# A change to a kernel

A Trainium2 kernel in raw Bass. Each change is traced through the code before it is run; then its result is given, and at the end why.

## The inputs

From the reference program:

~~~python
kernel_name = 'mk_prb_d1_jaxref_r4_78d7f6'
_drawn_inputs = setup_inputs
def setup_inputs(seed: int=0):
    np.random.seed(seed)
    _w = jnp.asarray
    def _L0_attn_setup():
        import jax, jax.numpy as jnp
        import numpy as np
        D_MODEL = 256
        D_STATE = 16
        D_CONV = 4
        EXPAND = 2
        D_INNER = D_MODEL * EXPAND
        B_SZ = 2
        SEQ = 1024
        key = jax.random.key(seed)
        ks = jax.random.split(key, 11)
        rn = lambda i, shape, scale=1.0: jax.random.normal(ks[i], shape, jnp.float32) * scale
        return {'x': rn(0, (B_SZ, SEQ, D_MODEL)), 'W_in': rn(1, (D_MODEL, D_INNER), D_MODEL ** (-0.5)), 'b_in': rn(2, (D_INNER,), 0.01), 'conv_w': rn(3, (D_INNER, 1, D_CONV), 0.1), 'conv_b': rn(4, (D_INNER,), 0.01), 'A': rn(5, (D_STATE, D_STATE), 0.1), 'Bp': rn(6, (D_STATE,)), 'Cp': rn(7, (D_STATE,)), 'Dp': rn(8, (1,)), 'W_out': rn(9, (D_INNER, D_MODEL), D_INNER ** (-0.5)), 'b_out': rn(10, (D_MODEL,), 0.01)}
    _L0_attn_in = _L0_attn_setup()
    def _L0_ffn_setup():
        import jax, jax.numpy as jnp
        import numpy as np
        NUM_HEADS = 16
        TOP_K = 2
        key = jax.random.key(seed)
        ks = jax.random.split(key, 5)
        B, S, D, E = (4, 512, 256, 8)
        scale = 0.02
        return {'x': jax.random.normal(ks[0], (B, S, D), dtype=jnp.float32), 'W_qkv': jax.random.normal(ks[1], (D, 3 * D), dtype=jnp.float32) * scale, 'b_qkv': jnp.zeros((3 * D,), dtype=jnp.float32), 'W_gate': jax.random.normal(ks[2], (D, E), dtype=jnp.float32) * scale, 'b_gate': jnp.zeros((E,), dtype=jnp.float32), 'W_experts': jax.random.normal(ks[3], (E, D, D), dtype=jnp.float32) * scale, 'b_experts': jnp.zeros((E, D), dtype=jnp.float32)}
    _L0_ffn_in = _L0_ffn_setup()
    _d = {'L0_attn_x': _L0_attn_in['x'], 'L0_attn_W_in': _L0_attn_in['W_in'], 'L0_attn_b_in': _L0_attn_in['b_in'], 'L0_attn_conv_w': _L0_attn_in['conv_w'], 'L0_attn_conv_b': _L0_attn_in['conv_b'], 'L0_attn_A': _L0_attn_in['A'], 'L0_attn_Bp': _L0_attn_in['Bp'], 'L0_attn_Cp': _L0_attn_in['Cp'], 'L0_attn_Dp': _L0_attn_in['Dp'], 'L0_attn_W_out': _L0_attn_in['W_out'], 'L0_attn_b_out': _L0_attn_in['b_out'], 'L0_ffn_W_qkv': _L0_ffn_in['W_qkv'], 'L0_ffn_b_qkv': _L0_ffn_in['b_qkv'], 'L0_ffn_W_gate': _L0_ffn_in['W_gate'], 'L0_ffn_b_gate': _L0_ffn_in['b_gate'], 'L0_ffn_W_experts': _L0_ffn_in['W_experts'], 'L0_ffn_b_experts': _L0_ffn_in['b_experts']}
    _x0 = _d['L0_attn_x']
    _d['L0_attn_x'] = jax.random.normal(jax.random.fold_in(jax.random.key(seed), 1), (8, 512, 256), dtype=_x0.dtype)
    del _x0
    return _d
def setup_inputs(seed=0):
    import zlib
    import numpy as np
    out = dict(_drawn_inputs(seed))
    spreads = {'L0_ffn_b_qkv': (0.0, 0.1),
     'L0_ffn_b_gate': (0.0, 0.273),
     'L0_ffn_b_experts': (0.0, 0.361)}
    factors = {'L0_attn_b_in': 8.0, 'L0_attn_b_out': 6.082, 'L0_ffn_W_qkv': 4.433}
    for name, (base, spread) in spreads.items():
        noise = np.random.default_rng([zlib.crc32(name.encode()), seed]).standard_normal(out[name].shape)
        drawn = base * np.exp(spread * noise) if base else spread * noise
        out[name] = jnp.asarray(drawn.astype(out[name].dtype))
    for name, factor in factors.items():
        out[name] = (out[name] * factor).astype(out[name].dtype)
    return out
~~~

## The kernel

This version passes the check below. Parts that the changes do not touch are left out, as marked.

~~~python
from collections import namedtuple
from contextlib import ExitStack
import concourse.bass as bass
from concourse import mybir
F32 = mybir.dt.float32
F32R = mybir.dt.float32r
I32 = mybir.dt.int32
ALU = mybir.AluOpType
ACT = mybir.ActivationFunctionType
AX = mybir.AxisListType
NB = 8
NG = 4 * NB
STEPS = 8 * NG
LAG = 11
END = STEPS + LAG + 7
NP = 3
NM = 2
NPAIR = NB // 2
NT = 23
NTILES = NPAIR * NT
BLOCKS = (1, 1, 1, 2)
W_QK, W_VG, W_E0, W_E1, W_IN, W_OUT, W_E2, W_E3 = range(8)
# ... lines 23 to 38 left out
def plan():
# ... lines 40 to 132 left out
    units, n, item, uses, frees, held = {}, 0, 0, [0] * 3, [0] * 3, [None] * 3
    used, free = [-9] * 3, [-9] * 3
    for t, row in steps.items():
        units[t] = []
        for k, (kind, b, i) in enumerate(row):
# ... lines 138 to 143 left out
            if kind == "E":
                free[bank] = u.read + 1
            elif kind == "Z":
                free[bank] = END if i == 0 else t
                if i == 1:
                    free[units[t][-1].bank] = t
            item += 2 * (kind == "O")
            held[bank] = u
            units[t].append(u)
# ... lines 153 to 159 stand in the diff
        ("y1", "DVE", 9, 5), ("k1", "DVE", 9, 5), ("t", "POOL", 10, 5), ("c", "POOL", 10, 5), ("h0", "POOL", 10, 5),
        ("h1", "POOL", 10, 5), ("l", "DVE", 11, 6)]
ON = {name: on for name, on, _, _ in GATE}
TILES = [(2 * (n // NT) + 1, n % NT) for n in range(NTILES)]
def tile(kind, n):
    return UNIT[kind, *TILES[n]]
def ranked(p):
    return UNIT["R", 2 * p + 1, 0].read
def gate_at(t, engine):
    for b in range(NB):
        for name, on, *late in GATE:
            if on == engine and UNIT["V", b, 3].t + 1 + late[b == NB - 1] == t:
                yield b, name
def early(t):
    return AT[t - 1][-1:] if t - 1 in AT else []
def late(t):
# ... lines 176 to 191 stand in the diff
            return ctx.enter_context(nc.sbuf_tensor(name, shape, dt))
        def sem(name):
            return ctx.enter_context(nc.semaphore(name))
        def F(ap):
            return ap.bitcast(F32)
# ... lines 197 to 199 left out
        TB = ctx.enter_context(nc.psum_tensor("TB", [128, 2, 512], F32))
        qst = sb("qst", [128, 3, 2, 512], F32R)
        kst = sb("kst", [128, 3, 2, 512], F32R)
# ... lines 203 to 217 left out
        qkh = sb("qkh", [128, 2, 512], F32R)
        qkl = sb("qkl", [128, 2, 512], F32R)
# ... lines 220 to 232 left out
        V = sb("V", [128, 2, 4, 16, 17])
        acc = sb("acc", [128, 3, 4, 256])
# ... lines 235 to 237 left out
        ys = sb("ys", [128, 2, 512])
# ... lines 239 to 262 left out
        ysb = sb("ysb", [128, 3, 256])
# ... lines 264 to 271 left out
        ex = sb("ex", [1, 2, NT])
        exi = sb("exi", [1, NT], I32)
        k128 = sb("k128", [128, 8])
        lower = sb("lower", [128, 8, 8])
        nth = sb("nth", [1, NT])
# ... lines 277 to 283 stand in the diff
        braw = tiny[32:42, 2, 0:256]
        bhi = halves[32:42, 0, :]
        blo = halves[32:42, 1, :]
        srs = th[0:5, :]
        am = ot[0:16, 128:160].rearrange("p (a c) -> p a c", a=2)
# ... lines 289 to 295 stand in the diff
        xln = xl[:, :].rearrange("p (a c) -> p a c", a=4)
        zh = xh[:, :].rearrange("p (a c) -> p a c", a=2)
        zl = xl[:, :].rearrange("p (a c) -> p a c", a=2)
        s_w = [sem(f"w_in{i}") for i in range(8)]
        s_c = [sem(f"const_in{i}") for i in range(8)]
# ... lines 301 to 316 stand in the diff
        s_free = [sem(f"bank_free{i}") for i in range(3)]
        s_hi = [sem(f"w_hi{i}") for i in range(8)]
        s_ex, s_mh, s_ot = sem("exp_done"), sem("max_hi"), sem("ot_copied")
        s_xgh = sem("x_rows_hi")
        s_xTh, s_V, s_qkh, s_zh = sem("xT_hi"), sem("V_copied"), sem("qk_hi"), sem("z_hi")
        s_th, s_yh, s_xh, s_mc = sem("tanh_done"), sem("y_hi"), sem("x_hi"), sem("mt_filled")
        s_pm0, s_Rh, s_bh = sem("decay_done"), sem("R_hi"), sem("b_hi")
        s_lo = [sem(f"w_lo{i}") for i in range(8)]
        s_init = sem("vector_init")
        s_mx = sem("max_done")
        s_bn, s_ag, s_ve, s_xn = sem("bn_done"), sem("aggr_done"), sem("var_done"), sem("xn_done")
        s_cv, s_y, s_rc = sem("conv_taps"), sem("y_done"), sem("recip_done")
        s_pos = sem("places")
        s_kv, s_kp, s_Rl = sem("krylov_copied"), sem("kernel_row"), sem("R_lo")
        s_bw, s_bl = sem("bias_products"), sem("b_lo")
        s_tri, s_num = sem("rank_consts"), sem("numbers")
        s_id, s_pc, s_pad, s_rs = sem("identity"), sem("pool_consts"), sem("pads"), sem("rstd_done")
        s_hp, s_wr = sem("half_power"), sem("ranks")
        s_xl, s_yl, s_mt, s_ad = sem("x_lo"), sem("y_lo"), sem("mt_added"), sem("att_added")
        s_gate = {"DVE": sem("gate_vector"), "POOL": sem("gate_pool"), "ACT": sem("gate_scalar")}
        def kp_rows(w):
            return w.rearrange("(k p) n -> p k n", p=128)
        stages = [
            (Pt[:, 0, :, :], wqk, wqkh[:, :, :], wqkl[:, :, :], 1.0),
            (Pt[:, 1, :, :].rearrange("p a c -> p (a c)")[:, 0:528].rearrange("p (k n) -> p k n", k=2), wvg,
             wvh[:, :, :], wvl[:, :, :], 1.0),
            (Bt[:, 0:2, :], wexp[:, 0:512], weh[:, :, 0:512], wel[:, :, 0:512], 1.0),
            (Bt[:, 2:4, :], wexp[:, 512:1024], weh[:, :, 512:1024], wel[:, :, 512:1024], 1.0),
            (Pt[:, 2, :, :], win, winh[:, :, :], winl[:, :, :], 1.0),
            (raw4[:, :, :], wout, wouth[:, :, :], woutl[:, :, :], 0.5),
            (raw2[:, :, :], wexp[:, 1024:1536], weh[:, :, 1024:1536], wel[:, :, 1024:1536], 1.0),
            (raw3[:, :, :], wexp[:, 1536:2048], weh[:, :, 1536:2048], wel[:, :, 1536:2048], 1.0),
# ... lines 349 to 355 stand in the diff
        def full(kind, b, i):
            u = UNIT[kind, b, i]
            return s_full[u.bank], u.use
        def freed(kind, b, i):
            u = UNIT[kind, b, i]
            return s_free[u.bank], u.frees
        def bank_read(u):
            return (s_mc, u.item + 2) if u.kind == "O" else (s_free[u.bank], u.frees)
# ... lines 364 to 370 stand in the diff
            return s_x[b % 3], 16 * (b // 3 if b % 3 == 0 else b // 3 + 1)
        PLACES = ("more", "tiles", "prior", "first", "rank", "mine", "place", "placei", "end", "over", "expert", "last",
                  "exi")
        def placed(p, name):
            return s_pos, len(PLACES) * p + PLACES.index(name) + 1
        def picks(b, k):
# ... lines 377 to 398 stand in the diff
            which = []
            def three(P, pairs, start=True, stop=True):
# ... lines 401 to 406 left out
            def unit(u):
# ... lines 408 to 410 left out
                if u.kind == "X":
                    e.wait_ge(s_mx, 8 * i + 8)
                    if i == 0:
                        e.wait_ge(s_init, 5)
# ... lines 415 to 434 left out
                elif u.kind == "Q":
                    half, w = divmod(i, 2)
# ... lines 437 to 480 left out
                elif u.kind == "M":
                    n = NT * (b // 2) + i
                    e.wait_ge(*freed("E", b, i))
# ... lines 484 to 494 left out
                elif u.kind == "O":
                    half, a2 = divmod(i, 2)
                    if a2 == 0:
                        e.wait_ge(s_yl, 4 * b + 2 * half + 2)
                        if half == 0:
                            e.wait_ge(*freed("C", b, 0))
                            if b == 0:
                                e.wait_ge(s_be, 48)
                                e.wait_ge(s_lo[W_OUT], 4)
                    for a in (2 * a2, 2 * a2 + 1):
                        o = P[:, 256 * (a % 2):256 * (a % 2) + 256]
                        ts = slice(128 * a, 128 * a + 128)
                        if half == 0:
                            e.matmul(o, cT[:, ts], be[:, :], start=True, stop=False)
                        ins = three(o, [((yh[:, 2 * half + k, ts], yl[:, 2 * half + k, ts]),
# ... lines 510 to 516 stand in the diff
                elif u.kind == "B":
                    if i == 0:
# ... lines 519 to 536 left out
            def score(t):
                g, a, jj = t // 8, t % 8 // 2, t % 2
                if t:
# ... lines 540 to 547 stand in the diff
                                   start=True, stop=True)
                ins.then_inc(s_S, 1)
            def turned(t):
# ... lines 551 to 553 left out
                else:
                    e.wait_ge(s_kp, 1)
# ... lines 556 to 562 left out
            def values(m):
                g, a = m // 4, m % 4
                e.wait_ge(s_ex, 2 * m + 2)
                if a == 0:
                    if g:
                        e.wait_ge(s_ot, g)
                    else:
                        e.wait_ge(s_init, 1)
# ... lines 571 to 573 left out
                for j in range(4):
                    ins = e.matmul(OB[32 * j:32 * j + 17, :], V[:, g // 4 % 2, a, 4 * (g % 4) + j, :],
                                   Pt[:, (2 * m + j % 2) % NP, j // 2, :], start=(a == 0), stop=(a == 3))
                ins.then_inc(s_PV, 1)
            def idle_turns(n):
                for _ in range(n):
# ... lines 580 to 589 stand in the diff
                if LAG <= t < STEPS + LAG:
                    turned(t - LAG)
# ... lines 592 to 594 left out
                for u in AT[t]:
                    unit(u)
# ... lines 597 to 608 stand in the diff
                stg, src, hi, lo, sc = stages[w]
                e.wait_ge(s_w[w], 16)
                e.activation(hi, stg, ACT.Copy, scale=sc).then_inc(s_hi[w], 1)
            def mt_copy(item, P):
                if item >= NM:
                    e.wait_ge(s_mt, item - NM + 1)
                return e.copy(mt[:, item % NM, :], P)
            def unit(u):
# ... lines 617 to 620 left out
                if u.kind == "X":
                    if i:
                        e.wait_ge(*max_rows(i - 1))
                    e.copy(mh[:, :], P[0:16, 0:128]).then_inc(s_mh, 1)
                elif u.kind == "T":
                    e.copy(xTh[:, i, :], P[:, :]).then_inc(s_xTh, 1)
                elif u.kind == "V":
                    if b >= 2 and i == 0:
                        e.wait_ge(s_PV, 16 * (b - 1))
                    e.copy(V[:, b % 2, i, :, 0:16], P[:, 0:256].rearrange("p (h d) -> p h d", h=16)).then_inc(s_V, 1)
                elif u.kind == "Q":
                    half, w = divmod(i, 2)
                    g = 4 * b + 2 * half
                    if w == 0:
# ... lines 635 to 641 stand in the diff
                    e.activation(qkh[:, w, :], P[:, :], ACT.Identity, bias=bq[:, m:m + 1]).then_inc(s_qkh, 1)
                elif u.kind == "Z":
                    e.wait_ge(*full("Z", b, 0))
                    for f in range(2):
                        e.copy(zh[:, f, :], FB[UNIT["Z", b, f].bank][:, :]).then_inc(s_zh, 1)
                elif u.kind == "Y":
# ... lines 648 to 650 left out
                    e.copy(uc[:, :], P[:, :]).then_inc(s_free[u.bank], 1)
                elif u.kind == "C":
                    if b:
                        e.wait_ge(*full("O", b - 1, 1))
                    e.copy(cT[:, :], P[0:72, :]).then_inc(s_free[u.bank], 1)
                elif u.kind == "E":
                    n = NT * (b // 2) + i
                    if n >= 2:
                        e.wait_ge(*full("M", *TILES[n - 2]))
                    e.copy(xgh[:, n % 2, :], P[:, 0:256]).then_inc(s_xgh, 1)
# ... lines 661 to 669 stand in the diff
                    for k in range(2):
                        mt_copy(u.item + k, P[:, 256 * k:256 * k + 256]).then_inc(s_mc, 1)
                elif u.kind == "B":
# ... lines 673 to 675 left out
                    e.copy(Bt[:, i, :], P[:, :]).then_inc(s_free[u.bank], 1)
            def tanh(b, d):
# ... lines 678 to 683 left out
                e.activation(th[:, :], ys[:, d % 2, :], ACT.Tanh, scale=0.5).then_inc(s_th, 1)
            def y_hi(b, d):
                e.wait_ge(s_y, 4 * b + d + 1)
                if b:
                    e.wait_ge(*full("O", b - 1, d // 2 * 2 + 1))
                elif d == 0:
                    e.wait_ge(*full("B", 0, 3))
                    e.wait_ge(s_lo[W_E2], 1)
                    e.wait_ge(s_lo[W_E3], 1)
                e.copy(yh[:, d, :], th[:, :]).then_inc(s_yh, 1)
            def x_hi(b, a):
# ... lines 695 to 697 left out
                e.copy(xhn[:, a, :], xn[:, a, :]).then_inc(s_xh, 1)
            def krylov(s):
                P = TB[:, s % 2, :]
                m = 1 << s
                e.wait_ge(s_kx, s + 1)
                if s < 8:
                    e.copy(Pm[:, (s + 1) % 2, :], P[0:16, 256:288]).then_inc(s_kv, 1)
                e.copy(V0[:, m:2 * m], P[0:16, 0:m]).then_inc(s_kv, 1)
            def at_start(t):
# ... lines 707 to 713 stand in the diff
                elif t == 4:
                    split(W_IN)
                elif t == 3:
                    split(W_E2)
                elif t == 5:
                    split(W_E3)
                elif t == 8:
                    e.wait_ge(s_br, 48)
                    e.copy(bhi, braw).then_inc(s_bh, 1)
# ... lines 723 to 726 left out
            e.dma_start(stages[W_QK][0], kp_rows(wqk)).then_inc(s_w[W_QK], 16)
            for i in (C_CP, C_DP):
                e.dma_start(*small[i]).then_inc(s_c[i], 16)
            e.dma_start(stages[W_VG][0], kp_rows(wvg)).then_inc(s_w[W_VG], 16)
            e.wait_ge(s_c[C_A], 16)
# ... lines 732 to 738 stand in the diff
                for u in early(t):
                    unit(u)
                T = t - LAG
                if 0 <= T < STEPS:
                    e.wait_ge(s_ST, T + 1)
                    if T >= NP:
                        e.wait_ge(s_PV, (T - NP) // 2 + 1)
                    else:
                        e.wait_ge(s_lo[(W_QK, W_VG, W_IN)[T]], 1)
                    e.activation(Pt[:, T % NP, :, :], TB[:, :, :], ACT.Exp, scale=0.25).then_inc(s_ex, 1)
                g, rest = divmod(t - LAG - 8, 8)
                if rest == 0 and 0 <= g < NG:
# ... lines 751 to 753 left out
                    else:
                        e.wait_ge(*full("G", 0, 0))
                        e.wait_ge(s_kr, 1)
# ... lines 757 to 759 left out
                    e.copy(ot[:, :], OB[:, :]).then_inc(s_ot, 1)
                for u in late(t):
                    unit(u)
                    if t == -1:
                        if (u.kind, u.i) == ("T", 1):
# ... lines 765 to 774 stand in the diff
                                         bias=dpc[:, :]).then_inc(s_kp, 1)
# ... lines 776 to 779 left out
                for b in range(NB):
# ... lines 781 to 787 left out
        def _(e):
            def split(w):
                stg, src, hi, lo, sc = stages[w]
# ... lines 791 to 795 left out
                else:
                    e.tensor_tensor(lo, stg, F(hi), ALU.subtract).then_inc(s_lo[w], 1)
# ... lines 798 to 817 left out
            def unit(u):
# ... lines 819 to 835 left out
                elif u.kind == "Q":
                    half, w = divmod(i, 2)
# ... lines 838 to 923 left out
            def gate(b, name):
# ... lines 925 to 929 left out
                src = 2 if name in ("x0", "q0") else 0
# ... lines 931 to 991 left out
            def at_start(t):
# ... lines 993 to 997 left out
                elif t == 2:
                    e.wait_ge(s_Rh, 1)
                    e.tensor_tensor(Rl[:, :], Rraw, F(Rh[:, :]), ALU.subtract).then_inc(s_Rl, 1)
                elif t == 4:
                    split(W_IN)
                elif t == 8:
                    e.wait_ge(s_bh, 1)
                    e.tensor_tensor(blo, braw, F(bhi), ALU.subtract).then_inc(s_bl, 1)
# ... lines 1006 to 1013 left out
            e.memset(OB[:, :], 0.0).then_inc(s_init, 1)
            e.memset(F(cst[:, :, :]), 0.0).then_inc(s_init, 1)
            e.memset(F(be[:, :]), 0.0).then_inc(s_init, 1)
            e.wait_ge(s_init, 2)
            e.memset(F(cst[:, :, 0:28]), 1.0).then_inc(s_init, 1)
# ... lines 1019 to 1032 stand in the diff
                    if t == tile("E", n).read + 1:
                        rows_lo(n)
                for u in early(t):
                    unit(u)
                for u in late(t):
                    unit(u)
                    if t == -1 and (u.kind, u.i) == ("T", 1):
# ... lines 1040 to 1058 left out
        def _(e):
# ... lines 1060 to 1080 left out
            def gate(b, name):
# ... lines 1082 to 1107 left out
                else:
                    if b == 0:
                        e.wait_ge(s_init, 4)
# ... lines 1111 to 1113 left out
            def split(w):
                stg, src, hi, lo, sc = stages[w]
                e.wait_ge(s_hi[w], 1)
                e.tensor_tensor(lo, stg, F(hi), ALU.subtract).then_inc(s_lo[w], 1)
            def unit(u):
                if u.kind == "O":
                    for k in range(2):
# ... lines 1121 to 1141 stand in the diff
                                         None).then_inc(s_sc, 16)
            def gather(n):
                p, j = divmod(n, NT)
                if j == 0:
                    e.wait_ge(s_sid, 16 * (p + 1))
                    e.wait_ge(s_xs, 16 * (2 * p + 2))
                if n >= 3:
# ... lines 1149 to 1170 stand in the diff
            e.affine_select(out=ident[:, :], in_=ident[:, :], compare_op=ALU.not_equal, fill=1.0, base=0,
                            pattern=[[-1, 128]], channel_multiplier=1).then_inc(s_id, 1)
            e.wait_ge(s_id, 2)
            e.memset(kp, 0.0).then_inc(s_id, 1)
            e.wait_ge(s_id, 3)
            for h in range(2):
                e.memset(F(kst[64 * h + 32:64 * h + 64, 0, :, :]), -1.0).then_inc(s_pad, 1)
# ... lines 1178 to 1182 left out
            for r in (1, 2):
                for h in range(2):
                    e.memset(F(kst[64 * h + 32:64 * h + 64, r, :, :]), -1.0).then_inc(s_pad, 1)
# ... lines 1186 to 1188 left out
            e.memset(V[:, :, :, :, 16:17], 1.0).then_inc(s_pc, 1)
# ... lines 1190 to 1193 left out
            e.wait_ge(s_tri, 3)
            e.affine_select(out=upper[:, :], in_=upper[:, :], compare_op=ALU.is_gt, fill=0.0, base=0, pattern=[[1, 128]],
# ... lines 1196 to 1215 stand in the diff
                        e.wait_ge(s_xh, 4 * b + a + 1)
                        e.tensor_tensor(xln[:, a, :], xn[:, a, :], F(xhn[:, a, :]), ALU.subtract).then_inc(s_xl, 1)
                for g in range(NG):
                    if t == UNIT["P", g // 4, g].read + 1:
# ... lines 1220 to 1231 left out
                for b, d in y_read(t - 7):
# ... lines 1233 to 1236 left out
                    e.tensor_tensor(yl[:, d, :], th[:, :], F(yh[:, d, :]), ALU.subtract).then_inc(s_yl, 1)
                for p in range(NPAIR):
# ... lines 1239 to 1241 left out
                        if t == ranked(p) + 2 + k // BLOCKS[p]:
                            scatter(p, k)
# ... lines 1244 to 1252 stand in the diff
                e.dma_start(*small[c]).then_inc(s_c[c], 16)
            def load_w(w):
                e.dma_start(stages[w][0], kp_rows(stages[w][1])).then_inc(s_w[w], 16)
            def load_x(b):
                e.dma_start(acc[:, b % 3, :, :], x[b].rearrange("(a p) d -> p a d", p=128)).then_inc(s_x[b % 3], 16)
            def stack(g):
                for h in range(2):
                    half_stack(e, g, h, s_st[g % 3])
            def max_row(g):
                e.wait_ge(*freed("X", g // 4, g))
                for h in range(2):
                    for k, m in enumerate((mh, ml)):
                        row = slice(64 * h + 48 + k, 64 * h + 49 + k)
                        e.dma_start(F(qst[row, g % 3, :, :]), F(m[8 * h:8 * h + 8, :])).then_inc(s_mr[g % 3], 16)
            for a in range(4):
                e.dma_start(acc[:, 0, a, :], x[0, 128 * a:128 * a + 128, :]).then_inc(s_x0[a], 16)
            for i in (C_BQ, C_BG, C_CW):
                load_const(i)
            load_w(W_E0)
            load_w(W_E1)
            e.dma_start(bwr[0:4, :], cwt).then_inc(s_bt, 16)
            e.dma_start(bwr[4:5, :], cb).then_inc(s_bt, 16)
# ... lines 1275 to 1288 stand in the diff
                if t == 3:
                    e.wait_ge(*freed("G", 0, 0))
                    e.wait_ge(s_kr, 1)
                    for k, shift in enumerate((0, 1, 2, 3, 3)):
                        e.dma_start(srs[k:k + 1, :], srow[:, shift:shift + 512]).then_inc(s_srs, 16)
                if t == 10:
                    e.wait_ge(s_bl, 1)
                    e.wait_ge(s_init, 3)
                    for part, src in ((slice(0, 10), bhi), (slice(10, 20), blo), (slice(20, 28), bhi[0:8, :])):
                        e.dma_start(F(be[part, :]), F(src)).then_inc(s_be, 16)
# ... lines 1299 to 1301 left out
                for b in range(NB):
                    if t == max(LN[b] + 5, 1 + b):
# ... lines 1304 to 1319 stand in the diff
                        e.wait_ge(s_sc, 256 * (p + 1))
                        e.dma_start(sid[:, p % 2, :, :],
                                    tab[128 * NT * p:128 * NT * p + 128 * NT, :].rearrange("(j p) w -> p j w", p=128)
                                    ).then_inc(s_sid, 16)
def kernel(**inputs):
# ... lines 1325 to 1333 left out
    lay = {
# ... lines 1335 to 1352 left out
        "wexp": t["L0_ffn_W_experts"].transpose(1, 0, 2).reshape(256, 2048),
        "bexp": t["L0_ffn_b_experts"],
    }
    nc = _bacc.Bacc("TRN2", target_bir_lowering=False, num_devices=1)
    arrays, args = {}, []
    for name, a in lay.items():
        a = _np.ascontiguousarray(a)
# ... lines 1360 to 1369 stand in the diff
~~~

## The check

Each version is built for the chip and then run in the instruction-level simulator with its race detector on. The run must end, and the outputs must be finite and agree with the reference within bounds. A version can fail by a data race, a semaphore race, a deadlock, NaN or inf, wrong values, a read of memory that it has not written, or a refusal by the build. The simulator fills memory that was never written with NaN and refuses most reads of bytes that still belong to an earlier tile. The race detector takes semaphore waits and drains, with what follows from them, as order. Queue order serves between TensorE's matmuls and transposes, except in the row-tile case below; on another engine it does not order a compute instruction's write after an earlier compute instruction's read, whatever the distance. It also counts as data races, when nothing orders them, two engines on one PSUM bank and 32-partition quadrant, reads included; two matmuls from different row tiles of one tiling mode into one bank and quadrant; and two Pool instructions in which different Q7 cores both read or both write the same 16 partitions, the cores being counted from each operand's start partition. A wait on an engine's compute instruction covers its earlier compute instructions. Most reads of SBUF or PSUM bytes last written under another tensor's name are refused, padding included.

## Change 1, to the kernel above

~~~diff
--- before.py
+++ after.py
@@ -153,7 +153,7 @@
     return units, xh, ln
 AT, XH, LN = plan()
 UNIT = {(u.kind, u.b, u.i): u for units in AT.values() for u in units}
-KRYLOV = {("T", 1): (6, 7), ("Q", 0): (8,)}
+KRYLOV = {("T", 1): (2, 3), ("Q", 0): (4,), ("Q", 1): (5,), ("V", 0): (6,), ("V", 1): (7,), ("V", 2): (8,)}
 GATE = [("m", "DVE", 0, 0), ("s", "POOL", 1, 0), ("e", "ACT", 2, 1), ("z", "DVE", 3, 2), ("r", "DVE", 3, 2),
         ("g", "POOL", 4, 2), ("x0", "DVE", 5, 3), ("q0", "DVE", 5, 3), ("w0", "POOL", 6, 3), ("y0", "DVE", 7, 4),
         ("k0", "DVE", 7, 4), ("d", "DVE", 7, 4), ("x1", "DVE", 7, 4), ("q1", "DVE", 7, 4), ("w1", "POOL", 8, 4),
@@ -176,16 +176,14 @@
     return AT[t][:-1] if t in AT else []
 def store_at(b):
     return max(UNIT["P", b, 4 * b + 3].read + 2, UNIT["O", b, 3].read + 3)
-def sums_at(t):
-    return [("S", b) for b in range(NB) if store_at(b) == t] + [("M", n) for n in range(NTILES)
-                                                                if tile("M", n).read + 2 == t]
-SUMS = {what: k + 1 for k, what in enumerate(w for t in range(END + 2) for w in sums_at(t))}
+def add_at(b, c):
+    return max([tile("M", NT * (b // 2) + NT - 1).read + 3] + [store_at(n) + 1 for n in (b, b ^ 1)]) + c
 def gate_count(b, name):
     mine = [n for n, on, _, _ in GATE if on == ON[name]]
     return b * len(mine) + mine.index(name) + 1
 def y_read(t):
     return [(u.b, u.i) for u in early(t) + late(t) if u.kind == "Y"]
-def program(nc, x, wqk, bqk, wvg, bv, bg, win, bin_, cw, cwt, cb, A, AT_, Bp, Cp, Dp, wout, bout, wexp, bexp, out, kd, rd, xs, tab):
+def program(nc, x, wqk, bqk, wvg, bv, bg, win, bin_, cw, cwt, cb, A, AT_, Bp, Cp, Dp, wout, bout, wexp, bexp, out, xs, tab, yb):
     ctx = ExitStack()
     with ctx:
         def sb(name, shape, dt=F32):
@@ -277,7 +275,7 @@
         sid = sb("sid", [128, 2, NT, 4], I32)
         idg = sb("idg", [128, 8, 2, 4], I32)
         cpc = sb("cpc", [16, 1])
-        dpc = sb("dpc", [1, 1])
+        dpc = sb("dpc", [128, 1])
         srow = tiny[0:1, 0:2, :].rearrange("p a c -> p (a c)")
         bwr = tiny[0:5, 2, :]
         binr = tiny[0:4, 3, :]
@@ -289,7 +287,7 @@
         Pm = ot[0:16, 192:256].rearrange("p (a c) -> p a c", a=2)
         V0 = th[0:16, :]
         W1 = ot[:, 0:192]
-        kp = ys[0:1, :, :].rearrange("p a c -> p (a c)")[:, 0:768]
+        kp = ysb[:, :, :].rearrange("p n c -> p (n c)")
         Rraw = ys[:, :, :].rearrange("p a c -> p (a c)")[:, 0:640]
         onesf = ot[:, 0:1]
         xhn = xh[:, :].rearrange("p (a c) -> p a c", a=4)
@@ -301,16 +299,17 @@
         s_x0 = [sem(f"x0_in{i}") for i in range(4)]
         s_x = [sem(f"x_in{i}") for i in range(3)]
         s_st = [sem(f"stack_in{i}") for i in range(3)]
-        s_st0 = sem("first_stack_in")
+        s_st0 = [sem(f"first_stack_in{i}") for i in range(2)]
         s_mr = [sem(f"max_rows_in{i}") for i in range(3)]
-        s_kd, s_rd, s_rr = sem("kd_out"), sem("rd_out"), sem("rraw_in")
+        s_rr = [sem(f"rraw_in{i}") for i in range(2)]
         s_bt, s_srs = sem("bias_rows_in"), sem("step_rows_in")
         s_br, s_be = sem("bias_raw_in"), sem("be_in")
-        s_xs, s_zero, s_tin = sem("x_rows_out"), sem("out_zeroed"), sem("places_out")
+        s_xs, s_tin, s_out = sem("x_rows_out"), sem("places_out"), sem("stored")
         s_sid = sem("places_in")
         s_sc = sem("places_scattered")
         s_xg = [sem(f"x_rows_in{i}") for i in range(3)]
-        s_sum = sem("summed")
+        s_ys = [sem(f"y_rows_out{i}") for i in range(3)]
+        s_sum = [sem(f"summed{b}") for b in range(NB)]
         s_S, s_ST, s_PV = sem("S_done"), sem("ST_done"), sem("PV_done")
         s_full = [sem(f"bank_full{i}") for i in range(3)]
         s_kx, s_kr = sem("krylov_mm"), sem("response_mm")
@@ -349,7 +348,7 @@
         ]
         small = [
             (am[:, 0, :], A), (am[:, 1, :], AT_), (V0[:, 0:1], Bp.rearrange("(p o) -> p o", o=1)),
-            (cpc[:, :], Cp.rearrange("(p o) -> p o", o=1)), (dpc[:, :], Dp.rearrange("(p o) -> p o", o=1)),
+            (cpc[:, :], Cp.rearrange("(p o) -> p o", o=1)), (dpc[:, :], bass.AP(Dp.tensor, 0, [[0, 128], [1, 1]])),
             (bq[:, :], bqk), (bgb[:, :], bg), (cwc[:, :, :], cw),
         ]
         C_A, C_AT, C_BP, C_CP, C_DP, C_BQ, C_BG, C_CW = range(8)
@@ -364,7 +363,7 @@
         def gate_done(b, name):
             return s_gate[ON[name]], gate_count(b, name)
         def stacked(g):
-            return s_st[g % 3], 192 * (g // 3 + 1) - 96 * (g % 3 == 0)
+            return s_st[g % 3], 192 * (g // 3 + 1) - 96 * (g % 3 < 2)
         def max_rows(g):
             return s_mr[g % 3], 64 * (g // 3 + 1)
         def x_loaded(b):
@@ -377,22 +376,27 @@
             return pick[:, 4 * (b % 2):4 * (b % 2) + 4, k, :]
         def gates(b, k):
             return idg[:, 4 * (b % 2):4 * (b % 2) + 4, k, 2].bitcast(F32)
-        def summed(what):
-            return s_sum, 16 * SUMS[what]
+        def sent(n):
+            return s_ys[n % 3], 16 * (n // 3 + 1)
         def half_stack(e, g, h, s):
             r, p = g % 3, 64 * (g % 2) + 32 * h
             b, half = g // 4, g % 4 // 2
-            for i in (0, 1):
-                e.wait_ge(*freed("Q", b, 2 * half + i))
             if g >= 3:
                 e.wait_ge(s_ST, 8 * (g - 2))
             else:
                 e.wait_ge(s_pad, 2 * g + 2)
             src = slice(p, p + 32)
-            for k, (q_part, k_part) in enumerate(((qkh, qkh), (qkh, qkl), (qkl, qkh))):
-                dst = slice(64 * h + 16 * k, 64 * h + 16 * k + 16)
-                e.dma_start(F(qst[dst, r, :, :]), F(q_part[src, 0, :])).then_inc(s, 16)
-                e.dma_start(F(kst[dst, r, :, :]), F(k_part[src, 1, :])).then_inc(s, 16)
+            for w, stack, low in ((0, qst, 2), (1, kst, 1)):
+                e.wait_ge(s_qkh, 4 * b + 2 * half + w + 1)
+                for k in [n for n in range(3) if n != low] + [low]:
+                    if k == low:
+                        e.wait_ge(*freed("Q", b, 2 * half + w))
+                    dst = slice(64 * h + 16 * k, 64 * h + 16 * k + 16)
+                    e.dma_start(F(stack[dst, r, :, :]), F((qkl if k == low else qkh)[src, w, :])).then_inc(s, 16)
+        def shifted_rows(e, k, s):
+            src = kp[16 * k:16 * k + 1, :]
+            e.dma_start(Rraw[16 * k:16 * k + 16, :],
+                        bass.AP(src.tensor, src.offset + 128 - 16 * k, [[src.ap[0][0], 1], [-1, 16], [1, 640]])).then_inc(s, 16)
         block = ctx.enter_context(nc.Block())
         @block.tensor
         def _(e):
@@ -510,7 +514,8 @@
                                          (wouth[:, 2 * half + k, :], woutl[:, 2 * half + k, :])) for k in range(2)],
                                     start=(half == 1))
                 elif u.kind == "G":
-                    e.wait_ge(s_rr, 16)
+                    e.wait_ge(s_rr[0], 64)
+                    e.wait_ge(s_rr[1], 64)
                     e.wait_ge(s_pc, 2)
                     for c, (lo, n, r) in enumerate(((0, 512, 128), (128, 384, 128), (256, 256, 128), (384, 128, 128))):
                         ins = e.matmul(P[0:1, lo:lo + n], onesf, Rraw[:, r:r + n], start=(c == 0), stop=(c == 3))
@@ -540,8 +545,8 @@
                     e.wait_ge(s_mx, t)
                 if t % 8 == 0:
                     e.wait_ge(*stacked(g))
-                if t == 0:
-                    e.wait_ge(s_st0, 96)
+                if t in (0, 8):
+                    e.wait_ge(s_st0[t // 8], 96)
                 for h in range(2):
                     rows = slice(64 * h, 64 * h + 48)
                     ins = e.matmul(SB[:, h, :], qst[rows, g % 3, jj, 128 * a:128 * a + 128], kst[rows, g % 3, jj, :],
@@ -580,10 +585,10 @@
                     e.matmul(OB[:, 0:128], ident[:, :], ident[:, :], start=True, stop=True)
             e.wait_ge(s_id, 2)
             e.wait_ge(s_init, 1)
-            idle_turns(5)
-            for s in range(6):
+            idle_turns(10)
+            for s in range(2):
                 krylov(s)
-                idle_turns(1)
+                idle_turns(2)
             for t in range(-1, END):
                 if 0 <= t < STEPS:
                     score(t)
@@ -597,12 +602,13 @@
                     if t == -1:
                         for s in KRYLOV.get((u.kind, u.i), ()):
                             krylov(s)
-                        if (u.kind, u.i) == ("Q", 1):
+                            idle_turns(2 * (u.kind == "T"))
+                        if (u.kind, u.i) == ("V", 3):
                             e.wait_ge(s_kv, 17)
                             e.wait_ge(s_c[C_CP], 16)
-                            e.matmul(TB[0:1, 1, :], cpc[:, :], V0[:, :], start=True, stop=True).then_inc(s_kr, 1)
-                if t == -1:
-                    idle_turns(10)
+                            e.matmul(TB[:, 1, :], cpc[:, 0:1].to_broadcast([16, 128]), V0[:, :], start=True,
+                                     stop=True).then_inc(s_kr, 1)
+                            idle_turns(4)
         @block.scalar
         def _(e):
             def split(w):
@@ -635,7 +641,8 @@
                         if g:
                             e.wait_ge(*stacked(g - 1))
                             if g == 2:
-                                e.wait_ge(s_st0, 96)
+                                e.wait_ge(s_st0[0], 96)
+                                e.wait_ge(s_st0[1], 96)
                         else:
                             e.wait_ge(s_c[C_BQ], 16)
                     m = 2 * w + half
@@ -661,9 +668,10 @@
                 elif u.kind == "M":
                     n = NT * (b // 2) + i
                     if n >= 3:
-                        e.wait_ge(*summed(("M", n - 3)))
+                        e.wait_ge(*sent(n - 3))
                     else:
-                        e.wait_ge(s_zero, 16 * NB)
+                        for k in range(2):
+                            e.wait_ge(s_rr[k], 64)
                     e.activation(ysb[:, n % 3, :], P[:, 0:256], ACT.Copy,
                                  scale=sid[:, b // 2 % 2, i, 2:3].bitcast(F32)).then_inc(s_free[u.bank], 1)
                 elif u.kind == "O":
@@ -707,7 +715,8 @@
                 if t == 0:
                     split(W_E0)
                 elif t == 2:
-                    e.wait_ge(s_rr, 16)
+                    e.wait_ge(s_rr[0], 64)
+                    e.wait_ge(s_rr[1], 64)
                     e.copy(Rh[:, :], Rraw).then_inc(s_Rh, 1)
                 elif t == 1:
                     split(W_E1)
@@ -732,7 +741,7 @@
             e.wait_ge(s_c[C_AT], 16)
             for k in range(2):
                 e.activation(Pm[:, 0, 16 * k:16 * k + 16], am[:, k, :], ACT.Tanh).then_inc(s_pm0, 1)
-            for s in range(6):
+            for s in range(2):
                 krylov(s)
             split(W_QK)
             for t in range(-1, END + 1):
@@ -765,10 +774,10 @@
                             split(W_VG)
                         for s in KRYLOV.get((u.kind, u.i), ()):
                             krylov(s)
-                        if (u.kind, u.i) == ("Q", 1):
+                        if (u.kind, u.i) == ("V", 2):
                             e.wait_ge(s_kr, 1)
                             e.wait_ge(s_id, 3)
-                            e.copy(kp[:, 256:768], TB[0:1, 1, :]).then_inc(s_kp, 1)
+                            e.copy(kp[:, 256:768], TB[:, 1, :]).then_inc(s_kp, 1)
                             e.wait_ge(s_kp, 1)
                             e.wait_ge(s_c[C_DP], 16)
                             e.activation(kp[:, 256:257], kp[:, 256:257], ACT.Identity,
@@ -1019,14 +1028,13 @@
             e.memset(mx[:, :, :, :], 0.0).then_inc(s_init, 1)
             e.memset(srow[:, 0:3], 0.0).then_inc(s_init, 1)
             e.memset(both[:, 8, :], 0.0).then_inc(s_init, 1)
-            e.memset(ysb[:, 0, :], 0.0).then_inc(s_init, 1)
             for k in range(9):
                 layer_norm(0, k)
             split(W_QK)
             for t in range(-1, END + 1):
                 if 0 <= t < STEPS:
                     largest(t)
-                for s in range(4):
+                for s in (3, 2, 1, 0):
                     for b, d in y_read(t - s - 1):
                         conv(b, d, s)
                 for n in range(NTILES):
@@ -1121,21 +1129,16 @@
                         grow(u.item + k, u.b, 2 * (u.i % 2) + k)
             def numbers(p):
                 tin = sid[:, p % 2, :, :]
-                if p:
-                    e.wait_ge(s_sc, 256 * p)
                 if p >= 2:
-                    e.wait_ge(*summed(("M", NT * (p - 1) - 1)))
+                    for n in range(NT * (p - 1) - 3, NT * (p - 1)):
+                        e.wait_ge(*sent(n))
                 e.iota(tin[:, :, 0:1], pattern=[[0, NT], [0, 1]], base=0, channel_multiplier=1).then_inc(s_num, 1)
-                e.iota(tin[:, :, 1:2], pattern=[[0, NT], [0, 1]], base=1024 * ((p - 1) % NPAIR),
-                       channel_multiplier=1).then_inc(s_num, 1)
+                e.iota(tin[:, :, 1:2], pattern=[[0, NT], [0, 1]], base=2048, channel_multiplier=1).then_inc(s_num, 1)
                 e.memset(tin[:, :, 2:4].bitcast(F32), 0.0).then_inc(s_num, 1)
-                for k in range(2):
-                    e.iota(idg[:, :, :, k:k + 1], pattern=[[128, 8], [0, 2], [0, 1]], base=1024 * p * k,
-                           channel_multiplier=1).then_inc(s_num, 1)
             def scatter(p, k):
                 e.wait_ge(*placed(p, "placei"))
                 e.wait_ge(s_tin, 16 * (p + 1))
-                e.wait_ge(s_num, 1 + 5 * p + 5)
+                e.wait_ge(s_num, 3 + 3 * p + 3)
                 for c in range(2):
                     n = 2 * k + c
                     e.indirect_dma_start(tab, bass.IndirectOffsetOnAxis(placei[:, n:n + 1], 0), idg[:, k, c, :],
@@ -1149,22 +1152,20 @@
                     e.wait_ge(*full("E", *TILES[n - 3]))
                 e.indirect_dma_start(xg[:, n % 3, :], None, xs[p],
                                      bass.IndirectOffsetOnAxis(sid[:, p % 2, j, 0:1], 0)).then_inc(s_xg[n % 3], 16)
-            def add(what):
-                kind, k = what
-                if SUMS[what] > 1:
-                    e.wait_ge(s_sum, 16 * SUMS[what] - 16)
+            def send(n):
+                e.wait_ge(*freed("M", *TILES[n]))
+                e.indirect_dma_start(yb[n // NT], bass.IndirectOffsetOnAxis(sid[:, n // NT % 2, n % NT, 1:2], 0),
+                                     ysb[:, n % 3, :], None).then_inc(s_ys[n % 3], 16)
+            def add(b, c):
+                p = b // 2
+                if c == 0:
+                    e.wait_ge(s_out, 16 * b + 16)
+                    for n in range(NT * p + NT - 3, NT * p + NT):
+                        e.wait_ge(*sent(n))
                 else:
-                    e.wait_ge(s_zero, 16 * NB)
-                if kind == "S":
-                    e.wait_ge(s_ad, 4 * k + 4)
-                    e.wait_ge(s_mt, UNIT["O", k, 3].item + 2)
-                    e.dma_start(out[k].rearrange("(a p) d -> p a d", p=128), acc[:, k % 3, :, :],
-                                accum_op=ALU.add).then_inc(s_sum, 16)
-                else:
-                    e.wait_ge(*freed("M", *TILES[k]))
-                    e.indirect_dma_start(out.rearrange("b t d -> (b t) d"),
-                                         bass.IndirectOffsetOnAxis(sid[:, k // NT % 2, k % NT, 1:2], 0),
-                                         ysb[:, k % 3, :], None, compute_op=ALU.add).then_inc(s_sum, 16)
+                    e.wait_ge(s_sum[b], 16)
+                e.dma_start(out[b], yb[p][1024 * c + 512 * (b % 2):1024 * c + 512 * (b % 2) + 512, :],
+                            accum_op=ALU.add, max_dma_last_dim=8192).then_inc(s_sum[b], 16)
             e.memset(mhalf[:, :], -0.5).then_inc(s_hp, 1)
             e.memset(ident[:, :], 0.0).then_inc(s_id, 1)
             e.wait_ge(s_id, 1)
@@ -1196,20 +1197,20 @@
                             channel_multiplier=-1).then_inc(s_tri, 1)
             e.affine_select(out=lower[:, :, :], in_=lower[:, :, :], compare_op=ALU.is_gt, fill=0.0, base=0,
                             pattern=[[1, 8], [-1, 8]], channel_multiplier=0).then_inc(s_tri, 1)
-            half_stack(e, 0, 1, s_st0)
+            half_stack(e, 0, 1, s_st0[0])
+            half_stack(e, 1, 1, s_st0[1])
             for k in range(8):
                 e.memset(k128[:, k:k + 1], 128.0 * k).then_inc(s_tri, 1)
             for j in range(NT):
                 e.memset(nth[:, j:j + 1], float(j)).then_inc(s_tri, 1)
             e.memset(idg[:, :, :, 2:4].bitcast(F32), 0.0).then_inc(s_num, 1)
+            for k in range(2):
+                e.iota(idg[:, :, :, k:k + 1], pattern=[[128, 8], [1024 * k, 2], [0, 1]], base=0,
+                       channel_multiplier=1).then_inc(s_num, 1)
             e.wait_ge(s_kp, 2)
-            e.dma_start(kd[:, 0:768], kp).then_inc(s_kd, 16)
-            e.wait_ge(s_kd, 16)
-            e.dma_start(bass.AP(rd.tensor, 0, [[897, 128], [1, 767]]),
-                        bass.AP(kd.tensor, 1, [[0, 128], [1, 767]])).then_inc(s_rd, 16)
-            e.wait_ge(s_rd, 16)
-            e.dma_start(Rraw, rd[:, 127:767]).then_inc(s_rr, 16)
-            for t in range(-1, END + 2):
+            for k in range(4, 8):
+                shifted_rows(e, k, s_rr[1])
+            for t in range(-1, END + 8):
                 for b in range(NB):
                     a = t - XH[b] - 1
                     if 0 <= a < 4:
@@ -1244,9 +1245,14 @@
                 for n in range(NTILES):
                     if t == tile("E", n).t - 4:
                         gather(n)
-                for what in sums_at(t):
-                    add(what)
-            e.wait_ge(s_sum, 16 * len(SUMS))
+                    if t == tile("M", n).read + 2:
+                        send(n)
+                for c in range(2):
+                    for b in range(NB):
+                        if t == add_at(b, c):
+                            add(b, c)
+            for b in range(NB):
+                e.wait_ge(s_sum[b], 32)
         @block.sync
         def _(e):
             def load_const(c):
@@ -1275,14 +1281,16 @@
             e.dma_start(binr, bin_).then_inc(s_bt, 16)
             for part, src in ((slice(32, 40), bexp), (slice(40, 41), bout), (slice(41, 42), bv)):
                 e.dma_start(tiny[part, 2, 0:256], src).then_inc(s_br, 16)
-            for w in (W_IN, W_E2, W_OUT):
+            load_x(1)
+            for w in (W_IN, W_E2, W_OUT, W_E3):
                 load_w(w)
             half_stack(e, 0, 0, s_st[0])
-            stack(1)
-            load_x(1)
-            load_w(W_E3)
+            half_stack(e, 1, 0, s_st[1])
+            e.wait_ge(s_kp, 2)
+            for k in range(4):
+                shifted_rows(e, k, s_rr[0])
             load_x(2)
-            for t in range(0, END + 2):
+            for t in range(0, END + 8):
                 g, rest = divmod(t + 5, 8)
                 if rest == 0 and 2 <= g < NG:
                     stack(g)
@@ -1304,16 +1312,16 @@
                         e.wait_ge(s_xn, 4 * b + 4)
                         e.dma_start(xs[b // 2][512 * (b % 2):512 * (b % 2) + 512, :].rearrange("(a p) d -> p a d", p=128),
                                     xn[:, :, :]).then_inc(s_xs, 16)
-                    if t == 9 + b:
-                        e.wait_ge(s_init, 8)
-                        e.dma_start(out[b].rearrange("(a p) d -> p a d", p=128),
-                                    ysb[:, 0:1, :].to_broadcast([128, 4, 256])).then_inc(s_zero, 16)
-                    if b >= 3 and t == store_at(b - 3) + 2:
-                        e.wait_ge(*summed(("S", b - 3)))
-                        load_x(b)
+                    if t == store_at(b):
+                        e.wait_ge(s_ad, 4 * b + 4)
+                        e.wait_ge(s_mt, UNIT["O", b, 3].item + 2)
+                        e.dma_start(out[b].rearrange("(a p) d -> p a d", p=128), acc[:, b % 3, :, :]).then_inc(s_out, 16)
+                        if b + 3 < NB:
+                            e.wait_ge(s_out, 16 * b + 16)
+                            load_x(b + 3)
                 for p in range(NPAIR):
                     if t == max(ranked(p) - 8, 1):
-                        e.wait_ge(s_num, 1 + 5 * p + 5)
+                        e.wait_ge(s_num, 3 + 3 * p + 3)
                         e.dma_start(tab[128 * NT * p:128 * NT * p + 128 * NT, :].rearrange("(j p) w -> p j w", p=128),
                                     sid[:, p % 2, :, :]).then_inc(s_tin, 16)
                     if t == ranked(p) + 3 + 8 // BLOCKS[p]:
@@ -1360,10 +1368,9 @@
         arrays[f"in_{name}"] = a
         args.append(nc.dram_tensor(f"in_{name}", a.shape, _mybir.dt.from_np(a.dtype), kind="ExternalInput").ap())
     o = nc.dram_tensor("out_0", (8, 512, 256), _mybir.dt.float32, kind="ExternalOutput").ap()
-    kd = nc.dram_tensor("kd", (1, 768), _mybir.dt.float32, kind="Internal").ap()
-    rd = nc.dram_tensor("rd", (128, 896), _mybir.dt.float32, kind="Internal").ap()
+    yb = [nc.dram_tensor(f"yb{p}", (2176, 256), _mybir.dt.float32, kind="Internal").ap() for p in range(NPAIR)]
     xs = [nc.dram_tensor(f"xs{p}", (1024, 256), _mybir.dt.float32, kind="Internal").ap() for p in range(NPAIR)]
     tab = nc.dram_tensor("tab", (128 * NTILES, 4), _mybir.dt.int32, kind="Internal").ap()
-    program(nc, *args, o, kd, rd, xs, tab)
+    program(nc, *args, o, xs, tab, yb)
     r = _run(nc, [arrays], core_ids=[0])
     return r.results[0]["out_0"]
~~~

### Trace

1. The hunks in order.
- `KRYLOV`: steps 2 to 8 move onto T1, Q0, Q1, V0, V1, V2.
- `sums_at`/`SUMS` go; `add_at` arrives. `program` loses `kd`, `rd` and gains `yb`.
- `dpc` becomes [128,1]; `kp` moves from row 0 of `ys` to all of `ysb`.
- Semaphores: `s_st0` and `s_rr` become pairs. `s_kd`, `s_rd`, `s_zero` go. `s_out`, `s_ys[3]` and `s_sum[NB]` arrive.
- `small`: Dp is broadcast. `stacked` subtracts 96 for g%3<2. `half_stack` is reordered; `shifted_rows` is new.
- PE: G waits, score waits, idle turns, and a response matmul 128 partitions wide.
- ACT: Q2, M and t==2 waits; `kp` copied on 128 partitions.
- DVE: the `ysb` memset goes; the loop over conv taps is reversed.
- Pool: `numbers`, `scatter`, `send`, `add`, one-time `idg` iotas, END+8.
- Sync: loads reordered, shifted rows, direct store of `acc` on `s_out`.
- DRAM: `yb[p]` (2176,256).

2. Krylov order. ACT counts `s_kv` twice for s<8 and once for s=8: 17, the value PE awaits after V3. ACT hooks on V2 and PE on V3. ACT's `late` omits the last unit of a row, which fits V3 being last. PE needs nothing that ACT issues after its V2 hook other than krylov(8), which ACT runs before `wait_ge(s_kr, 1)`. No cycle in the printed lines; the row contents are left out. krylov(8) uses TB bank 0. The response uses bank 1, last read by krylov(7), which the count of 17 covers.

3. Response operands. `cpc[:, 0:1].to_broadcast([16, 128])` against V0 [16,512] gives 512 fp32 columns, one bank, on 128 partitions. Every partition holds the same row. The Pool memset of `kp` is waited by `s_id` 3, and ACT's copy precedes its bias instruction through `s_kp` 1. `dpc` has 128 written values through `s_c[C_DP]`. Closed.

4. Shifted rows. Row r=16k+j takes kp[128-r+c], c from 0 to 639. The minimum is 128-127=1 and the maximum 767, inside 768. The old path gave `rd[p,127+c]` = kd[128+c-p], which is equal. Dim 0 holds the partition and the later steps stay inside the row, as the Trainium skill's DMA page requires. Four DMAs on each semaphore make 64, matching both waits. Destinations are disjoint in blocks of 16 partitions.

5. `ysb` reuse. ACT M for n<3 waits both `s_rr[k]` at 64, so the DMA reads of `kp` are over. The removed zero memset had only the removed zero-fill as its printed reader. Closed.

6. Stacks. w=0 sends high to blocks 0 and 1 and low to 2; w=1 sends high to 0 and 2 and low to 1, the same layout as before. Each half is 6×16=96. g=1 now places 96 on `s_st[1]`, so stacked(1)=96 and stacked(4)=384-96=288. g=2 stays at 192. `s_qkh` needs 4b+2half+w+1, one count per Q. ACT Q2 waits stacked(1) and both `s_st0`. PE scores t=0 and t=8 wait their `s_st0` at 96. Closed.

7. Numbers. Pool counts memset 1, iotas 2, then 3 per pair: 3+3p+3 matches both waits. `idg` column 1 is 1024c+128a+partition, with a from 0 to 7. Padding is 2048+partition, at most 2175, inside 2176. `add` reads 1024c+512(b%2), the matching rows. The removed `s_sc` wait no longer protects `idg` columns 0 and 1, and they are no longer rewritten. Column 2 is rewritten by gate lines left out, so no finding there.

8. `send`. M(n) waits sent(n-3), which protects `ysb`. For p=2, `numbers` waits n=20,21,22, one on each semaphore; sent(20)=16×7=112, covering all earlier uses of `s_ys[2]`. Do two sends hit the same row? There are 2944 slots for 2048 picks, so 896 are padding over 128 trash rows. Sends n and n+1 can both be in flight and write the same trash row. That is a possible DRAM write overlap. Its values are never read by `add`. Whether the detector resolves indirect rows is not shown; sixteen unordered scatters to unique `tab` rows pass.

9. `add`. c=0 waits the last three sends and `s_out`; c=1 waits `s_sum[b]` at 16. The two accumulates on one `out[b]` are therefore serial, and different b touch different bytes. The end waits 32 on each. Closed except for `s_out`.

10. `s_out` by hand. Sync issues store b with +16. For b=0 to 4, `if b + 3 < NB` leads to `e.wait_ge(s_out, 16 * b + 16)`, so the next store starts after this one has landed. b=0: 16; b=2: 48; b=4: 80. For b=5, 6, 7 that wait is absent. Store 6 has only `s_ad` 28 and `s_mt` before it; store 7 has `s_ad` 32 and `s_mt`.

11. Does something else order store 7 after store 6 has landed? The other `s_out` waits are Pool's in `add`. add(6,0) waits 112, but `add_at` puts it at store_at(7)+1 or later because `b ^ 1` is 7. Pool's `grow` work that feeds store 7's `s_mt` wait comes before it. So nothing printed waits for 112 before store 7 is issued. `acc` slots 0 and 1 differ, so no buffer wait joins them. Whether stores 6 and 7 can both be in flight when Pool waits 112 is not settled by these waits.

12. Consequence. If they can, then with 96 reached, 8 increments from store 6 and 8 from store 7 meet 112. The Trainium skill (DMA: Bandwidth & Descriptors) says completion is not FIFO per issuing engine, and that two DMAs in flight on one semaphore let a wait pass before the earlier one has landed. The accumulate into `out[6]` could then precede part of its plain store. Large time gaps make this unlikely in values, but a gap is not an order. Other streams here use a semaphore per slot, such as `s_x0`, `s_c` and `s_ys`.

13. Weighing. The shared `s_out` wait at 112 is present on every schedule, and steps 10 to 12 found no closing line. The trash-row overlap is met earlier, but depends on tracking of indirect destinations. Krylov, shifted rows, stacks and counts close. The forecast is a semaphore race on `s_out`, with real room for a pass if the large gap between stores satisfies the detector.

Verdict before the run: it fails with a semaphore race (chance of passing: 41 in 100).

### Result

The version failed with a data race.

~~~text
RaceCondition: Single-core race (core 0)
WRITE(yb0) without proper synchronization with prior op WRITE(yb0) that updates y_rows_out2 to 16, but this WRITE only waited on y_rows_out2 >= 0. Both are SDMA packets (numbered per (queue, engine) ring, over the whole run, in the order their producers registered them): prior is packet #41 on SWDGE queue 0 (qPoolDynamic) engine 7; current is packet #42 on SWDGE queue 0 (qPoolDynamic) engine 7: same ring (engine 7), but no packet from #41 up to (not including) #42 carries DMB or WB, and a bit on the later packet itself orders nothing before it. Remedy: DMB or WB on the earlier packet (or one b [cut]
Prior Instruction I-12933 :  PL DMACopy out=[dt.float32@yb0_set:[[256, 2176], [1, 256]]] in=[dt.float32@ysb_set+512:[[768, 128], [1, 256]], dt.int32@sid_set+9:[[184, 128], [1, 1]], R[Pool_last_index_12931]] queue=qPoolDynamic mode=Copy oob_is_err=True cce_op=AluOpType.bypass single_packet=False ant_dge_precooked=False  update:S[y_rows_out2]+=16
Current Instruction I-12937 :  PL DMACopy out=[dt.float32@yb0_set:[[256, 2176], [1, 256]]] in=[dt.float32@ysb_set:[[768, 128], [1, 256]], dt.int32@sid_set+13:[[184, 128], [1, 1]], R[Pool_last_index_12935]] queue=qPoolDynamic mode=Copy oob_is_err=True cce_op=AluOpType.bypass single_packet=False ant_dge_precooked=False  update:S[y_rows_out0]+=16
~~~

## Trying a fix

Step 8 found it: `sid` offsets 9 and 13 are column 1 of tiles 2 and 3, whose unordered sends share padding rows, here packets 41 and 42 (remedy text cut). Each padding slot needs its own `yb` row. The `s_out` wait that steps 10 to 12 asked for is added too.

~~~diff
--- before.py
+++ after.py
@@ -1134,5 +1134,5 @@
                         e.wait_ge(*sent(n))
                 e.iota(tin[:, :, 0:1], pattern=[[0, NT], [0, 1]], base=0, channel_multiplier=1).then_inc(s_num, 1)
-                e.iota(tin[:, :, 1:2], pattern=[[0, NT], [0, 1]], base=2048, channel_multiplier=1).then_inc(s_num, 1)
+                e.iota(tin[:, :, 1:2], pattern=[[128, NT], [0, 1]], base=2048, channel_multiplier=1).then_inc(s_num, 1)
                 e.memset(tin[:, :, 2:4].bitcast(F32), 0.0).then_inc(s_num, 1)
             def scatter(p, k):
@@ -1317,6 +1317,6 @@
                         e.wait_ge(s_mt, UNIT["O", b, 3].item + 2)
                         e.dma_start(out[b].rearrange("(a p) d -> p a d", p=128), acc[:, b % 3, :, :]).then_inc(s_out, 16)
+                        e.wait_ge(s_out, 16 * b + 16)
                         if b + 3 < NB:
-                            e.wait_ge(s_out, 16 * b + 16)
                             load_x(b + 3)
                 for p in range(NPAIR):
@@ -1369,5 +1369,5 @@
         args.append(nc.dram_tensor(f"in_{name}", a.shape, _mybir.dt.from_np(a.dtype), kind="ExternalInput").ap())
     o = nc.dram_tensor("out_0", (8, 512, 256), _mybir.dt.float32, kind="ExternalOutput").ap()
-    yb = [nc.dram_tensor(f"yb{p}", (2176, 256), _mybir.dt.float32, kind="Internal").ap() for p in range(NPAIR)]
+    yb = [nc.dram_tensor(f"yb{p}", (4992, 256), _mybir.dt.float32, kind="Internal").ap() for p in range(NPAIR)]
     xs = [nc.dram_tensor(f"xs{p}", (1024, 256), _mybir.dt.float32, kind="Internal").ap() for p in range(NPAIR)]
     tab = nc.dram_tensor("tab", (128 * NTILES, 4), _mybir.dt.int32, kind="Internal").ap()
~~~

Padding row 2048+128j+partition is unique in a pair and ends at 4991, inside 4992 rows; picks keep rows 0 to 2047, so no two sends of a pair meet. Sends 0 and 1 were equally unordered yet passed, so rows appear to be resolved. Sync's unconditional wait puts each store after the previous one's landing and needs only its own DMA. Left-out gate writes to `idg` and the accumulating stores remain untested risks, but a pass is likelier. Chance of passing: 80 in 100.

The patched version passed the check.

The run confirms the padding hunks: with distinct rows no race on `yb` is left, and the sends stay concurrent (not run on a chip). "Each padding slot needs its own `yb` row" is too strict: a wait on `sent(n - 1)` in `send` would also order them. The `s_out` hunk was not tested alone, and the first run stopped earlier. Its wait at b=7 orders no later store.

## Why change 1 failed

The rule is the check's own: two unordered writes of the same bytes are a data race, even in rows that nobody reads. Before the change, `add` waited on `s_sum` for the preceding sum, so padding rows shared between tiles were written in turn.

The code settles the chip's side: `add` reads rows 0 to 2047 only, so whichever padding write lands last changes no output.

The trace in hindsight. Step 8 found the place and let it go: "Whether the detector resolves indirect rows is not shown". It did not need to be shown, since the stated check exempts no indirect write. If whole tensors were compared, neighbouring sends would race at once; if rows are compared, shared padding rows race. "Its values are never read by `add`" bears on harm, while this check, as the first run shows, counts unordered overlaps of writes whether or not they are read. Step 7 had checked the padding for bounds only.

Step 13 then ranked `s_out` first, although sends come earlier. The first run ended before it could bear on `s_out`, and the patched version changed those lines together with the padding, so neither run shows a semaphore race there. For a wait for at least a count, a later store's increment is safe if it is ordered after the wait or after the increments that the wait counted. No printed wait on `s_out` gives that order for stores 6 and 7, though other lines may. The hunk supplies it.

To carry over. When serialised indirect writes become concurrent, check that all the indices, padding included, are distinct between every two writes that no wait orders, because this check counts an overlap even in rows that nobody reads.
